# A change to a kernel

A Trainium2 kernel in raw Bass. Each change is traced through the code before it is run; then its result is given, and at the end why.

## The inputs

From the reference program:

~~~python
kernel_name = 'mk_gnn_preln_d4_gnn_r32_9e9c52'
~~~

The reference program's inputs, by name, type and shape:

~~~text
x: float32 [3125, 32]
src: int32 [103125]
dst: int32 [103125]
edge_attr_2: float32 [103125, 2]
edge_attr_3: float32 [103125, 3]
L0_gnn_w: float32 [4, 32, 32]
L0_gnn_fc_w: float32 [1, 64]
L0_gnn_fc_b: float32 [1]
L0_gnn_bias: float32 [32]
L1_gnn_W1_l: float32 [32, 64]
L1_gnn_b1: float32 [64]
L1_gnn_W1_r: float32 [32, 64]
L1_gnn_W2_l: float32 [64, 32]
L1_gnn_b2: float32 [32]
L1_gnn_W2_r: float32 [64, 32]
L2_gnn_g: float32 [32, 96]
L2_gnn_mu: float32 [3, 2]
L2_gnn_sigma: float32 [3, 2]
L2_gnn_root: float32 [32, 32]
L2_gnn_bias: float32 [32]
L3_gnn_stn1_w: float32 [125, 1, 64]
L3_gnn_stn1_b: float32 [64]
L3_gnn_stn2_w: float32 [125, 64, 64]
L3_gnn_stn2_b: float32 [64]
L3_gnn_stn3_w: float32 [64, 64]
L3_gnn_stn3_b: float32 [64]
L3_gnn_stn4_w: float32 [64, 3]
L3_gnn_stn4_b: float32 [3]
L3_gnn_conv_w: float32 [125, 32, 32]
L3_gnn_conv_b: float32 [32]
~~~

## The kernel

This version passes the check below. Parts that the changes do not touch are left out, as marked.

~~~python
from contextlib import ExitStack
import concourse.bass as bass
from concourse import mybir
F32 = mybir.dt.float32
I32 = mybir.dt.int32
BF16 = mybir.dt.bfloat16
ALU = mybir.AluOpType
ACT = mybir.ActivationFunctionType
AX = mybir.AxisListType
P = 128
N = 3125
E = 103125
NB = -(-N // P)
NP = NB * P
NH = NB + 1
HB = 13
STEPS = E // (HB * P) + 1
# ... lines 18 to 22 left out
GROUP = 16
HI = NB * 8
WIDE = NP // 4
# ... lines 26 to 35 left out
        self.per_tile = P // chunk
        self.tiles = self.blocks * block_tiles
# ... lines 38 to 43 left out
class Chain:
    def __init__(self, eng, sem):
        self.eng, self.sem, self.n = eng, sem, 0
    def step(self, ins):
        ins.then_inc(self.sem, 1)
        self.n += 1
        self.eng.wait_ge(self.sem, self.n)
    def put(self, ins):
        ins.then_inc(self.sem, 1)
        self.n += 1
# ... lines 54 to 74 left out
    at, done = whole * width, (whole * P + full * HB) * width
    sp.dma_start(tile[0:full, at:at + HB * width], flat[whole * P * width:done].rearrange("(p f) -> p f", p=full)).then_inc(loaded, 16)
    sp.dma_start(tile[full:full + 1, at:at + left * width], flat[done:E * width].rearrange("(p f) -> p f", p=1)).then_inc(loaded, 16)
def stage_setup(nc, g, ins):
    R = g.R
    with ExitStack() as c:
        sb = lambda name, shape, dt: c.enter_context(nc.sbuf_tensor(name, shape, dt))
        sem = lambda name: new_sem(nc, c, name)
        iota_i = sb("su_iota_i", [P, P], I32)
# ... lines 84 to 100 left out
        with nc.Block() as block:
            @block.gpsimd
            def _(pool):
                nc.gpsimd.iota(iota_i[:], [[1, P]], base=0, channel_multiplier=0).then_inc(iotas, 1)
# ... lines 105 to 112 left out
            def _(dve):
# ... lines 114 to 122 left out
                nc.vector.tensor_copy(g.iota_row[:], iota_i[:])
                ch.step(nc.vector.tensor_copy(g.pidx[:], pidx_i[:]))
                nc.vector.tensor_copy(g.digits[:], iota_i[:].unsqueeze(2).to_broadcast([P, P, HB]))
                nc.vector.tensor_scalar(g.minus_pidx[:], g.pidx[:], -1.0, None, ALU.mult)
                ch.step(nc.vector.tensor_copy(node_f[:], node_i[:]))
                nc.vector.tensor_scalar(g.valid[:], node_f[:, 0:NB], float(N), None, ALU.is_lt)
                nc.vector.tensor_copy(g.node_id[:], node_f[:, 0:NB])
                nc.vector.tensor_scalar(pg_i[:], pidx_i[:], R.shift, None, ALU.logical_shift_right)
                ch.step(nc.vector.tensor_scalar(cg_i[:], iota_i[:], R.shift, None, ALU.logical_shift_right))
                nc.vector.tensor_copy(g.sixteenth[:], pg_i[:])
# ... lines 133 to 136 left out
                nc.vector.tensor_scalar(R.mask[:], g.iota_row[:, 0:R.per_tile], g.sixteenth[:], None, ALU.is_equal)
                nc.vector.tensor_copy(g.ident_bf[:], g.ident[:])
                nc.vector.tensor_scalar(R.mask_t[:], cg_f[0:R.per_tile, :], g.pidx[0:R.per_tile, :], None, ALU.is_equal)
# ... lines 140 to 159 left out
def one_hot(nc, g, to, digit):
    shape = [P, to.shape[1], HB]
    return nc.vector.tensor_tensor(to[:], g.digits[:, 0:shape[1], :], digit.unsqueeze(1).to_broadcast(shape), ALU.is_equal)
def stage_histogram(nc, g):
    keys = ("src",)
    k, two = g.R.key, range(2)
    with ExitStack() as c:
        sb = lambda name, shape, dt: c.enter_context(nc.sbuf_tensor(name, shape, dt))
# ... lines 168 to 170 left out
        lo1 = [sb(f"hi_lo1_{i}", [P, P, HB], BF16) for i in two]
        hi1 = [sb(f"hi_hi1_{i}", [P, NH, HB], BF16) for i in two]
        count = c.enter_context(nc.psum_tensor("hi_count", [P, NH], F32))
        stored, steps, split = sem("hi_stored"), sem("hi_steps"), sem("hi_split")
        onehots, counted = sem("hi_onehots"), sem("hi_counted")
        with nc.Block() as block:
# ... lines 177 to 184 left out
            def _(dve):
# ... lines 186 to 193 left out
                def half(step, slot):
                    cols = bass.ds(step * HB, HB)
                    one_hot(nc, g, lo1[slot], g.lo[k][:, cols])
                    one_hot(nc, g, hi1[slot], g.hi[k][:, cols]).then_inc(onehots, 1)
# ... lines 198 to 206 left out
            def _(pe):
                nc.tensor.matmul(count[:], g.zero_bf[:], g.zero_bf[:, 0:NH], start=True, stop=False)
                with pe.Fori(0, STEPS // 2) as i:
                    for slot in two:
                        pe.wait_ge(onehots, i * 2 + (slot + 1))
                        for j in range(HB):
                            last = nc.tensor.matmul(count[:], lo1[slot][:, :, j], hi1[slot][:, :, j], start=False, stop=False)
                        last.then_inc(counted, 1)
                nc.tensor.matmul(count[:], g.zero_bf[:], g.zero_bf[:, 0:NH], start=False, stop=True).then_inc(counted, 1)
def stage_starts(nc, g, o):
    with ExitStack() as c:
        sb = lambda name, shape, dt: c.enter_context(nc.sbuf_tensor(f"{name}_{o.name}", shape, dt))
# ... lines 219 to 225 left out
        ps_in = c.enter_context(nc.psum_tensor(f"st_ps_in_{o.name}", [P, NB], F32))
        ps_tot = c.enter_context(nc.psum_tensor(f"st_ps_tot_{o.name}", [P, NB], F32))
        steps, needed, summed = sem("st_steps"), sem("st_needed"), sem("st_summed")
        with nc.Block() as block:
            @block.vector
            def _(dve):
# ... lines 232 to 235 left out
                ch.step(nc.vector.scalar_tensor_tensor(o.inv_degree[:], deg, 1.0, o.inv_degree[:], ALU.min, ALU.mult))
                ch.step(nc.vector.tensor_scalar(tmp_i[:], deg, float(o.chunk - 1), None, ALU.add))
                ch.step(nc.vector.tensor_scalar(tmp_i[:], tmp_i[:], o.shift, None, ALU.logical_shift_right))
                ch.step(nc.vector.tensor_copy(need[:], tmp_i[:]))
                ch.step(nc.vector.scalar_tensor_tensor(need[:], need[:], 0.0, g.valid[:], ALU.max, ALU.mult))
# ... lines 241 to 243 left out
                ch.step(nc.vector.tensor_tensor_scan(upto[:], g.ones[:, 0:NB], total[:], 0.0, ALU.mult, ALU.add))
# ... lines 245 to 247 left out
                ch.step(nc.vector.tensor_scalar(o.slot0[:, 0:NB], start[:], float(o.chunk), None, ALU.mult))
                ch.step(nc.vector.tensor_add(marked[:], start[:], need[:]))
                ch.step(nc.vector.tensor_scalar(marked[:], marked[:], -1.0, 0.0, ALU.add, ALU.max))
                ch.step(nc.vector.tensor_copy(o.last[:], marked[:]))
                ch.step(nc.vector.tensor_scalar(marked[:], need[:], 1.0, -PAD_START, ALU.min, ALU.mult))
                ch.step(nc.vector.tensor_scalar(marked[:], marked[:], PAD_START, None, ALU.add))
# ... lines 254 to 265 left out
def stage_sort(nc, g, o):
    W = o.words
    A = W - 1
    with ExitStack() as c:
        sb = lambda name, shape, dt: c.enter_context(nc.sbuf_tensor(f"so_{o.name}_{name}", shape, dt))
        ps = lambda name, shape: c.enter_context(nc.psum_tensor(f"so_{o.name}_{name}", shape, F32))
        sem = lambda name: new_sem(nc, c, f"so_{o.name}_{name}")
        two = range(2)
        row = [sb(f"row{i}", [P, P * HB], I32) for i in two]
# ... lines 275 to 277 left out
        lo1 = [sb(f"lo1{i}", [P, P, HB], BF16) for i in two]
        hi1 = [sb(f"hi1{i}", [P, NH, HB], BF16) for i in two]
        same = sb("same", [P, HB, P], BF16)
        rank = [sb(f"rank{i}", [P, HB], F32) for i in two]
        counts = sb("counts", [P, NH, HB + 1], F32)
# ... lines 283 to 286 left out
        part_i = sb("part_i", [P, HB], I32)
# ... lines 288 to 294 left out
        looks_read, placed, taken = sem("looks_read"), sem("placed"), sem("taken")
# ... lines 296 to 301 left out
        with nc.Block() as block:
# ... lines 303 to 322 left out
            def _(dve):
                ch = Chain(dve, steps)
                def digits(step, b, turn, first):
                    cols = bass.ds(step * HB, HB)
                    dve.wait_ge(row_in[b], turn * 16 + 16)
                    one_hot(nc, g, lo1[b], g.lo[o.key][:, cols])
                    one_hot(nc, g, hi1[b], g.hi[o.key][:, cols]).then_inc(onehots, 1)
                    keys = row[b][:].rearrange("p (e j) -> p e j", j=HB)
                    for j in range(HB):
                        last = nc.vector.scalar_tensor_tensor(same[:, j, :], keys[:, :, j], g.key_f[o.key][:, bass.ds(step * HB + j, 1)],
                                                              g.before[:], ALU.is_equal, ALU.mult, accum_out=rank[b][:, j:j + 1])
# ... lines 334 to 336 left out
                    nc.vector.tensor_copy(counts[:, :, 0], before)
                    ch.step(nc.vector.tensor_copy(counts[:, :, 1:HB + 1], ps_hist[b][:].rearrange("p j k -> p k j")))
                    flat = lambda t: t[:].rearrange("p k j -> p (k j)")
                    nc.vector.tensor_tensor_scan(flat(table[b]), flat(g.later), flat(counts), 0.0, ALU.mult, ALU.add).then_inc(tables, 1)
                    dve.wait_ge(tables, step + 1)
                def places(step, b, turn, first):
                    cols = bass.ds(step * HB, HB)
# ... lines 344 to 346 left out
                    ch.step(nc.vector.tensor_reduce(slot[:], pick[:], AX.X, ALU.add))
                    ch.step(nc.vector.tensor_add(slot_i[:], slot[:], rank[b][:]))
                    nc.vector.tensor_scalar(part_i[:], slot_i[:], P - 1, None, ALU.bitwise_and)
# ... lines 350 to 352 left out
                    nc.vector.scalar_tensor_tensor(place[b][:], part_i[:], float(o.tiles), tile_i[:], ALU.mult, ALU.add)
                    nc.vector.tensor_copy(rec[b][:, :, 0], g.key_i[o.other][:, cols])
                    nc.vector.tensor_copy(rec[b][:, :, 1:W].bitcast(F32),
                                          g.attr[o.attr][:, bass.ds(step * (HB * A), HB * A)].rearrange("p (j a) -> p j a", a=A)).then_inc(placed, 1)
                digits(0, 0, 0, True)
                digits(1, 1, 0, False)
                places(0, 0, 0, True)
                ch.restart()
                digits(2, 0, 1, False)
                places(1, 1, 0, True)
                with dve.Fori(1, half - 1) as i:
                    ch.restart()
                    for b in two:
                        digits(i * 2 + (b + 1), 1 - b, i + b, False)
                        places(i * 2 + b, b, i, False)
                ch.restart()
                digits(STEPS - 1, 1, half - 1, False)
# ... lines 370 to 372 left out
            def _(pe):
                def histograms(step, b):
                    pe.wait_ge(onehots, step + 1)
                    for j in range(HB):
                        last = nc.tensor.matmul(ps_hist[b][:, j, :], lo1[b][:, :, j], hi1[b][:, :, j], start=True, stop=True)
# ... lines 378 to 412 left out
            def _(pool):
                mark_first_chunks(pool, g, o, marked)
                bound = pool.to_reg(o.slots - 1)
                with pool.Fori(0, half) as i:
                    for b in two:
                        pool.wait_ge(placed, i * 2 + (b + 1))
                        pool.sem_inc(taken, 1)
# ... lines 420 to 432 left out
def stage_spread(nc, g, name, rows, width, marks, to, scattered=None, by_word=False):
    o = g.R
    per = o.chunks // P
    with ExitStack() as c:
        sb = lambda nm, shape: c.enter_context(nc.sbuf_tensor(f"{name}_{nm}", shape, F32))
        ps = lambda nm, shape: c.enter_context(nc.psum_tensor(f"{name}_{nm}", shape, F32))
# ... lines 439 to 446 left out
        goes_on_t, held_t, before = sb("goes_on_t", [width, P]), sb("held_t", [width, P + 1]), sb("before", [P, width])
# ... lines 448 to 453 left out
        with nc.Block() as block:
# ... lines 455 to 467 left out
            def _(dve):
                ch = Chain(dve, steps)
                dve.wait_ge(loaded, 32)
                ch.put(nc.vector.memset(held_t[:, 0:1], 0.0))
                ch.step(nc.vector.tensor_reduce(whole[:], keep[:], AX.X, ALU.min))
                ch.put(nc.vector.tensor_copy(goes_on[:], whole[:].to_broadcast([P, width])))
                for k in range(width):
                    ch.put(nc.vector.tensor_tensor_scan(spread[:, :, k], keep[:], marked[:, :, k], 0.0, ALU.mult, ALU.add))
# ... lines 476 to 479 left out
                nc.vector.tensor_tensor_scan(held_t[:, 1:P + 1], goes_on_t[:], ps_ends[:], 0.0, ALU.mult, ALU.add).then_inc(held, 1)
                dve.wait_ge(back, 1)
                ch.step(nc.vector.tensor_copy(before[:], ps_before[:]))
                for k in range(width):
                    nc.vector.tensor_tensor_scan(spread[:, :, k], keep[:], marked[:, :, k], before[:, k:k + 1],
                                                 ALU.mult, ALU.add).then_inc(spreads, 1)
# ... lines 486 to 492 left out
def collect_rows(pool, o, sums, to, got, blocks=range(NB)):
# ... lines 494 to 497 left out
def stage_collect(nc, g, name, o, sums, to, ahead=None):
# ... lines 499 to 507 left out
def stage_dense(nc, g, name, src, k, width, dst, weight_parts, collect=None):
    per = P // k
# ... lines 510 to 512 left out
    RING = 3
    blocks = lambda q: min(per, NB - q * per)
    with ExitStack() as c:
        sb = lambda nm, shape, dt=F32: c.enter_context(nc.sbuf_tensor(f"{name}_{nm}", shape, dt))
        sem = lambda nm: new_sem(nc, c, f"{name}_{nm}")
        wide = sb("wide", [per * k, per * width])
        cols = sb("cols", [per * k, groups, P])
        ps_t = [c.enter_context(nc.psum_tensor(f"{name}_ps_t{i}", [per * k, wave, P], F32)) for i in range(RING)]
        ps_o = [c.enter_context(nc.psum_tensor(f"{name}_ps_o{i}", [P, wave, per * width], F32)) for i in range(RING)]
        zeroed, loaded, turned, copied, done, taken = (
            sem(n) for n in ("zeroed", "loaded", "turned", "copied", "done", "taken"))
        with nc.Block() as block:
# ... lines 525 to 538 left out
            def _(dve):
                nc.vector.memset(wide[:], 0.0).then_inc(zeroed, 1)
                flat = dst[:].rearrange("p b w -> p (b w)")
                for n, qs in enumerate(waves):
# ... lines 543 to 551 left out
                    last.then_inc(taken, 1)
            @block.tensor
            def _(pe):
# ... lines 555 to 562 left out
                def products(n):
                    pe.wait_ge(copied, n + 1)
                    if n >= RING:
                        pe.wait_ge(taken, n - RING + 1)
                    for at, q in enumerate(waves[n]):
                        m = blocks(q)
                        last = nc.tensor.matmul(ps_o[n % RING][:, at, 0:m * width], cols[0:m * k, q, :], wide[0:m * k, 0:m * width],
# ... lines 570 to 579 left out
            def _(act):
                for n, qs in enumerate(waves):
                    act.wait_ge(turned, n + 1)
                    full = [q for q in qs if blocks(q) == per]
                    if full:
                        last = nc.scalar.copy(cols[:, full[0]:full[-1] + 1, :], ps_t[n % RING][:, 0:len(full), :])
                    if len(full) < len(qs):
                        words = blocks(qs[-1]) * k
                        last = nc.scalar.copy(cols[0:words, qs[-1], :], ps_t[n % RING][0:words, len(full), :])
                    last.then_inc(copied, 1)
def layernorm(ch, nc, g, t, out, act):
    b3 = lambda ap: ap.unsqueeze(2).to_broadcast([P, NB, F])
    ch.step(nc.vector.tensor_reduce(t.mean[:], g.x[:], AX.X, ALU.add))
    ch.step(nc.vector.tensor_scalar(t.mean[:], t.mean[:], 1.0 / F, None, ALU.mult))
    ch.step(nc.vector.tensor_sub(t.centred[:], g.x[:], b3(t.mean[:])))
    ch.step(nc.vector.tensor_mul(t.square[:], t.centred[:], t.centred[:]))
    ch.step(nc.vector.tensor_reduce(t.var[:], t.square[:], AX.X, ALU.add))
    ch.step(nc.vector.tensor_scalar(t.var[:], t.var[:], 1.0 / F, EPS_LN, ALU.mult, ALU.add))
# ... lines 598 to 602 left out
class NormBuffers:
    def __init__(self, nc, c, name):
        sb = lambda nm, shape: c.enter_context(nc.sbuf_tensor(f"{name}_{nm}", shape, F32))
# ... lines 606 to 609 left out
def stage_attention_inputs(nc, g, ins):
    with ExitStack() as c:
        sb = lambda name, shape, dt=F32: c.enter_context(nc.sbuf_tensor(name, shape, dt))
# ... lines 613 to 618 left out
        with nc.Block() as block:
# ... lines 620 to 632 left out
            def _(dve):
                ch = Chain(dve, steps)
                dve.wait_ge(loaded, 80)
                for half in range(2):
                    ch.step(nc.vector.tensor_mul(prod[:], w[:], fc[:, half * F:(half + 1) * F].unsqueeze(1).to_broadcast([F, 4, F])))
                    ch.step(nc.vector.tensor_reduce(g.att_w[:, half * 4:half * 4 + 4], prod[:], AX.X, ALU.add))
def stage_attention_tables(nc, g, ins):
    with ExitStack() as c:
        sb = lambda name, shape, dt=F32: c.enter_context(nc.sbuf_tensor(name, shape, dt))
        sem = lambda name: new_sem(nc, c, name)
        row = sb("a1_row", [P, NB, FAR])
        off = sb("a1_off", [P, NB])
        steps, made, stored = sem("a1_steps"), sem("a1_made"), sem("a1_stored")
        with nc.Block() as block:
# ... lines 647 to 652 left out
            def _(dve):
# ... lines 654 to 657 left out
                ch.step(nc.vector.tensor_scalar(off[:], g.valid[:], BIG, -BIG, ALU.mult, ALU.add))
                ch.step(nc.vector.tensor_add(row[:, :, F + 1:F + 5], g.att[:, :, 4:8], off[:].unsqueeze(2).to_broadcast([P, NB, 4])))
                dve.sem_inc(made, 1)
def stage_attention_spline(nc, g, weights, sums64):
    o = g.R
    C8, S, V = o.per_tile, o.chunk, o.vb
    W, parts = 4 * (F + 1), V // P
    with ExitStack() as c:
        sb = lambda name, shape, dt=F32: c.enter_context(nc.sbuf_tensor(f"at_{name}", shape, dt))
        sem = lambda name: new_sem(nc, c, f"at_{name}")
        two = range(2)
# ... lines 669 to 678 left out
        sums = sb("sums", [F + 1, 4, TB, C8])
# ... lines 680 to 682 left out
        both = sb("both", [F + 1, 4, 2, V])
        factor, decay = both[:, :, 0, :], both[:, :, 1, :]
        run = [sb(f"run{b}", [F + 1, 4, V]) for b in two]
        rows = [sb(f"rows{b}", [P, parts, W]) for b in two]
        bank = [c.enter_context(nc.psum_tensor(f"at_bank{k}", [P, 512], F32)) for k in range(8)]
# ... lines 688 to 698 left out
        steps, taken, terms = sem("steps"), sem("taken"), sem("terms")
# ... lines 700 to 708 left out
        with nc.Block() as block:
            @block.sync
            def _(sp):
# ... lines 712 to 724 left out
                def factors(n, b, turn):
                    cols = bass.ds(n * V, V)
# ... lines 727 to 729 left out
                    sp.dma_start(keep[b][:], o.keep[cols].rearrange("(a v) -> a v", a=1).to_broadcast([4, V])).then_inc(line_in[b], 16)
                    sp.wait_ge(made, n + 1)
                    sp.dma_start(g.factor[:, :, cols], pair[b][:]).then_inc(factors_out[b], 16)
                    sp.wait_ge(factors_out[b], turn * 16 + 16)
                    sp.dma_start(both[:], g.factor[:, :, cols].unsqueeze(0).to_broadcast([F + 1, 4, 2, V])).then_inc(factors_in, 16)
# ... lines 735 to 743 left out
            def _(pool):
                def gather(i, b, reused=True):
# ... lines 746 to 749 left out
                    pool.sem_inc(taken, 1)
# ... lines 751 to 808 left out
            def _(dve):
                dve.sem_inc(shifts, 1)
                ch = Chain(dve, steps)
                def join(n, b, first):
# ... lines 813 to 818 left out
                    for h in range(4):
                        ch.put(nc.vector.tensor_tensor_scan(run[b][:, h, :], decay[:, h, :],
                                                            sums[:, h, :, :].rearrange("f t c -> f (t c)"),
                                                            run[1 - b][:, h, V - 1:V], ALU.mult, ALU.add))
                    ch.wait()
                    dve.sem_inc(scanned, 1)
                def factors(n, b, turn):
                    dve.wait_ge(line_in[b], turn * 32 + 32)
                    ch.step(nc.vector.tensor_scalar(fade[b], keep[b][:], 1.0e38, -1.0e38, ALU.mult, ALU.add))
                    ch.step(nc.vector.tensor_tensor_scan(upto[b][:], fade[b], line[b], upto[1 - b][:, V - 1:V], ALU.add, ALU.max))
                    nc.vector.tensor_sub(line[b], line[b], upto[b][:]).then_inc(differences, 1)
                    ch.put(nc.vector.tensor_sub(fade[b][:, 0:1], upto[1 - b][:, V - 1:V], upto[b][:, 0:1]))
# ... lines 831 to 834 left out
                ch.put(nc.vector.memset(run[1][:], 0.0))
                ch.step(nc.vector.memset(upto[1][:], 0.0))
                sl.begin_vector(dve, ch)
                def one(n, b, turn, first=False, second=False):
# ... lines 839 to 841 left out
                    ch.step(nc.vector.scalar_tensor_tensor(leaky[:], score[:], 0.2, score[:], ALU.mult, ALU.max))
# ... lines 843 to 869 left out
            def _(act):
# ... lines 871 to 877 left out
                def store_rows(n, b, turn):
                    act.wait_ge(rows_turned, n + 2)
                    act.wait_ge(rows_out[b], turn * 16 + 16)
                    nc.scalar.copy(rows[b][:], ps_rows).then_inc(rows_copied, 1)
                    act.wait_ge(rows_copied, n + 2)
                    act.dma_start(g.att_sums[bass.ds(n * V, V), :].rearrange("(q p) w -> p q w", p=P), rows[b][:]).then_inc(rows_out[b], 16)
                def one(n, b, turn, first=False):
                    act.wait_ge(far_in[b], turn * (16 * TB) + 16 * TB)
                    act.wait_ge(turned, n + 1)
                    nc.scalar.copy(term[:], far[b][:, :, F + 1:F + 5]).then_inc(terms, 1)
# ... lines 888 to 894 left out
                    for k in two:
                        half = slice(k * (TB // 2), (k + 1) * (TB // 2))
                        last = nc.scalar.copy(sums[:, :, half, :].rearrange("f h t c -> f t h c"), ps_sum[k])
# ... lines 898 to 919 left out
def stage_attention_mean(nc, g, got, normed):
    with ExitStack() as c:
        weight = c.enter_context(nc.sbuf_tensor("am_weight", [P, NB, 4], F32))
        steps = new_sem(nc, c, "am_steps")
        with nc.Block() as block:
            @block.vector
            def _(dve):
# ... lines 927 to 930 left out
                ch.step(nc.vector.scalar_tensor_tensor(weight[:], g.degree[g.R.key][:, 0:NB].unsqueeze(2).to_broadcast([P, NB, 4]), 1.0,
                                                       weight[:], ALU.min, ALU.mult))
                ch.step(nc.vector.tensor_mul(normed[:].rearrange("p b (h f) -> p b h f", f=F), v[:, :, :, 0:F],
                                             weight[:].unsqueeze(3).to_broadcast([P, NB, 4, F])))
class Spline:
    def __init__(self, nc, c, g, name, fin, fout, sums, near=None, shared=None):
        o = g.R
        self.nc, self.g, self.o, self.fin, self.fout, self.sums = nc, g, o, fin, fout, sums
        self.near, self.shared = near, shared
        self.C8, self.V = o.per_tile, o.vb
# ... lines 941 to 953 left out
        sb = lambda nm, shape, dt=F32: c.enter_context(nc.sbuf_tensor(f"{name}_{nm}", shape, dt))
# ... lines 955 to 976 left out
        self.rows = sb("rows", [P, self.parts, fout])
# ... lines 978 to 985 left out
    def banks(self, c, name):
        ps = lambda nm, shape: c.enter_context(self.nc.psum_tensor(f"{name}_{nm}", shape, F32))
# ... lines 988 to 1003 left out
    def begin_vector(self, dve, ch):
        nc = self.nc
        ends = 3.0e38
        for k, (lo, hi) in enumerate(((ends, 0.0), (-ends, 0.0), (0.0, 0.0), (0.0, -ends), (0.0, ends))):
            nc.vector.memset(self.lows[:, k:k + 1], float(k - 1))
            nc.vector.memset(self.highs[:, k:k + 1], float(k + 1))
# ... lines 1010 to 1022 left out
    def points(self, dve, ch, m, b, turn, first=False):
# ... lines 1024 to 1026 left out
        if self.near is not None:
# ... lines 1028 to 1033 left out
            ch.step(nc.vector.tensor_scalar(self.pos[:], self.pos[:], 4.0, None, ALU.mult))
        else:
            ch.step(nc.vector.tensor_scalar(self.pos[:], pseudo, 4.0, None, ALU.mult))
# ... lines 1037 to 1042 left out
        ch.put(nc.vector.tensor_sub(up[:], x, wide(self.lows[:])))
        ch.step(nc.vector.tensor_sub(down[:], wide(self.highs[:]), x))
        ch.put(nc.vector.tensor_tensor(up[:], up[:], wide(self.floor[:]), ALU.max))
# ... lines 1046 to 1051 left out
        for k in range(2):
            if k == 1 or not first:
                dve.wait_ge(self.products, m * TB + (1 - (1 - k) * self.HT))
            ts = slice(k * self.HT, (k + 1) * self.HT)
# ... lines 1056 to 1063 left out
        if self.fin == 1:
            ch.step(nc.vector.tensor_scalar(far[:, :, 0], self.rec[b][:, :, 0], float(N), None, ALU.is_lt))
# ... lines 1066 to 1075 left out
    def scan(self, dve, ch, m):
# ... lines 1077 to 1080 left out
        nc.vector.tensor_tensor_scan(self.run[:], self.keep[:], self.ps_out[:], self.carry[:], ALU.mult, ALU.add).then_inc(self.scanned, 1)
# ... lines 1082 to 1093 left out
    def outer_products(self, pe, m, third=None):
        ring = len(self.ps_outer)
        for t in range(TB):
# ... lines 1097 to 1105 left out
            for r in range(self.RG):
                part = slice(r * self.KR, (r + 1) * self.KR)
# ... lines 1108 to 1144 left out
    def copy_products(self, act, m):
        act.wait_ge(self.made, m + 1)
        if self.fin == 1:
            act.wait_ge(self.products, m * TB + (TB + 1))
            for k, bank in enumerate(self.ps_outer):
                cols = slice(k * self.bank * self.C8, (k * self.bank + bank.shape[1]) * self.C8)
                last = self.nc.scalar.copy(self.outer[:, :, cols].rearrange("k f (t c) -> k t f c", c=self.C8), bank[:])
            last.then_inc(self.outers, 1)
            return
        for q in range(TB // self.BT):
            act.wait_ge(self.products, m * TB + (q * self.BT + self.BT + 1))
            cols = slice(q * self.BT * self.C8, (q + 1) * self.BT * self.C8)
            to = self.outer[:, :, cols].rearrange("k f (t r c) -> k t f r c", r=self.RG, c=self.CR)
            for r in range(self.RG):
                self.nc.scalar.copy(to[:, :, :, r, :], self.ps_outer[q % len(self.ps_outer)][r][:]).then_inc(self.outers, 1)
    def store_rows(self, act, m):
        act.wait_ge(self.turned, m + 2)
        act.wait_ge(self.out, m * 16 + 16)
        self.nc.scalar.copy(self.rows[:], self.ps_by_chunk[:]).then_inc(self.copied, 1)
# ... lines 1164 to 1169 left out
def stage_spline_gathered(nc, g, name, weights, fin, fout, sums, table, near):
    with ExitStack() as c:
        sl = Spline(nc, c, g, name, fin, fout, sums, near=near)
        sl.banks(c, name)
        steps, taken = new_sem(nc, c, f"{name}_steps"), new_sem(nc, c, f"{name}_taken")
# ... lines 1175 to 1177 left out
        with nc.Block() as block:
# ... lines 1179 to 1191 left out
            def _(pool):
                def gather(i, b):
                    pool.wait_ge(sl.loaded[b], i * sl.loads + sl.loads)
                    pool.sem_inc(taken, 1)
# ... lines 1196 to 1232 left out
                def step(n, nxt, turn):
                    sl.outer_products(pe, n)
                    if nxt is not None:
                        sl.near_shifts(pe, n + 1, nxt, turn)
                    sl.through_weights(pe, n)
                    sl.turn(pe, n)
# ... lines 1239 to 1251 left out
def stage_spline_ones(nc, g, name, weights, fin, fout, sums, scattered):
    with ExitStack() as c:
# ... lines 1254 to 1256 left out
        o, two = g.R, range(2)
        first, rest = range(min(2, sl.XS)), range(2, sl.XS)
        with nc.Block() as block:
# ... lines 1260 to 1277 left out
            def _(dve):
# ... lines 1279 to 1285 left out
                nc.vector.tensor_scalar(g.near[:, :, 0:4], g.att[:, :, 0:4], g.fc_b[:], None, ALU.add).then_inc(near_made, 1)
# ... lines 1287 to 1309 left out
            def _(act):
                sl.begin_scalar(act)
                sl.copy_products(act, 0)
                with act.Fori(1, o.blocks) as n:
                    sl.copy_products(act, n)
                    sl.store_rows(act, n - 1)
                sl.store_rows(act, o.blocks - 1)
                sl.end_scalar(act)
def stage_adjacency(nc, g, collect):
    o = g.R
    groups = o.tiles // GROUP
# ... lines 1321 to 1326 stand in the diff
        sem = lambda name: new_sem(nc, c, f"ad_{name}")
        two = range(2)
        rec = sb("rec", [P, o.tiles, o.words], I32)
# ... lines 1330 to 1342 stand in the diff
        out_low, out_high = sem("out_low"), sem("out_high")
        stored = [sem(f"stored{b}") for b in two]
        collected = rows_sem(nc, "ad_collected")
        with nc.Block() as block:
            @block.gpsimd
            def _(pool):
                nc.gpsimd.iota(iota_i[:], [[1, HI]], base=0, channel_multiplier=0).then_inc(iotas, 1)
                collect_rows(pool, *collect, collected)
            @block.sync
            def _(sp):
                sp.dma_start(rec[:].rearrange("p t w -> p (t w)"), o.rec.rearrange("(p t) w -> p (t w)", p=P)).then_inc(loaded, 16)
                sp.dma_start(node_f[:], g.near_chunk[4].rearrange("(g c) -> c g", c=P),
                             allow_slow_non_contiguous=True).then_inc(nodes_in, 16)
                for h in range(4):
                    sp.dma_start(g.near_rows.rearrange("(t h) c -> h t c", h=4)[h], g.near_chunk[h].rearrange("(t c) -> t c", c=o.per_tile)).then_inc(near_out, 16)
                for b in two:
                    sp.sem_inc(stored[b], 16)
                with sp.Fori(0, groups // 2) as i:
                    for b in two:
                        n = i * 2 + b
                        sp.wait_ge(out_low, n + 1)
                        sp.wait_ge(out_high, n + 1)
                        sp.dma_start(g.adjacent[bass.ds(n * P, P), :], by_chunk[b][:].rearrange("p k l -> p (k l)")).then_inc(stored[b], 16)
                for b in two:
                    sp.wait_ge(stored[b], 16 * (groups // 2) + 16)
                sp.wait_ge(near_out, 64)
            @block.vector
            def _(dve):
# ... lines 1371 to 1382 stand in the diff
                    nc.vector.tensor_tensor(lo1[b][:], digits[:], lo[:, cols].unsqueeze(1).to_broadcast(shape), ALU.is_equal)
                    for j in range(GROUP):
                        last = nc.vector.tensor_scalar(cell1[b][:, j, :], cells[:], cell[:, bass.ds(n * GROUP + j, 1)], None, ALU.is_equal)
                    last.then_inc(onehots, 1)
                def evacuate(n, b, turn):
                    dve.wait_ge(turned, n * 2 + 1)
                    dve.wait_ge(stored[b], turn * 16 + 16)
                    nc.vector.tensor_copy(by_chunk[b][:, 0:cut, :], ps_half[0][:, 0:cut, :]).then_inc(out_low, 1)
                for b in two:
                    one_hots(b, b)
                with dve.Fori(0, groups // 2 - 1) as i:
                    for b in two:
                        n = i * 2 + b
                        dve.wait_ge(counted, n * sets + sets)
                        one_hots(n + 2, b)
                        evacuate(n, b, i)
                for b in two:
                    evacuate(groups - 2 + b, b, groups // 2 - 1)
                dve.wait_ge(nodes_in, 16)
                nc.vector.tensor_copy(g.chunk_node[:], node_f[:])
            @block.tensor
            def _(pe):
                def products(n, b, first=False):
                    pe.wait_ge(onehots, n + 1)
# ... lines 1407 to 1415 stand in the diff
                        if h == 0:
                            pe.wait_ge(taken, n * sets + sets)
                        if not first:
                            pe.wait_ge(out, n)
                        for k in range(at, to):
                            last = nc.tensor.transpose(ps_half[h][:, k - at, :], counts[b][:, k, :], g.ident_bf[:])
                        last.then_inc(turned, 1)
                products(0, 0, first=True)
                products(1, 1)
                transposes(0, 0, first=True)
                with pe.Fori(0, groups // 2 - 1) as i:
                    for b in two:
                        products(i * 2 + (b + 2), b)
                        transposes(i * 2 + (b + 1), 1 - b)
                transposes(groups - 1, 1)
            @block.scalar
            def _(act):
                def copy_sets(n, b, first=False):
                    if not first:
                        act.wait_ge(turned, n * 2 - 2)
# ... lines 1436 to 1443 stand in the diff
                    nc.scalar.copy(by_chunk[b][:, cut:NB, :], ps_half[1][:, 0:NB - cut, :]).then_inc(out_high, 1)
                copy_sets(0, 0, first=True)
                copy_sets(1, 1, first=True)
                evacuate(0, 0, 0)
                with act.Fori(0, groups // 2 - 1) as i:
                    for b in two:
                        copy_sets(i * 2 + (b + 2), b)
                        evacuate(i * 2 + (b + 1), 1 - b, i + b)
                evacuate(groups - 1, 1, groups // 2 - 1)
class HeldCounts:
    def __init__(self, nc, c, g, name, groups):
        self.g, self.groups = g, list(groups)
        self.tile = c.enter_context(nc.sbuf_tensor(f"{name}_counts", [P, len(self.groups), NP], BF16))
# ... lines 1457 to 1460 left out
def stage_neighbours(nc, g, name, table, to, beside=None, degree=None, held=(), collect=None, scatter=None):
    o = g.R
    groups = o.tiles // GROUP
    RING = 4
    others = [n for n in range(groups) if not any(n in h.groups for h in held)]
    W, BANK = 3 * F + 1, 512
# ... lines 1467 to 1470 left out
    with ExitStack() as c:
        sb = lambda nm, shape, dt=F32: c.enter_context(nc.sbuf_tensor(f"{name}_{nm}", shape, dt))
# ... lines 1473 to 1475 left out
        rows = work[:, 0:groups * F].rearrange("p (n f) -> p n f", f=F)
        rest = work[:, groups * F:(groups + most) * F].rearrange("p (n f) -> p n f", f=F)
        sums = work[0:W, :]
        parts = sb("parts", [P, groups, W + 1], BF16)
        counts = [sb(f"counts{b}", [P, NP], BF16) for b in range(RING)]
        fold = sb("fold", [W, F + 1])
        ps_sum = [c.enter_context(nc.psum_tensor(f"{name}_ps_sum{k}", [P, BANK], F32)) for k in range(banks)]
        ps_fold = c.enter_context(nc.psum_tensor(f"{name}_ps_fold", [P, BANK], F32))
# ... lines 1484 to 1489 left out
        with nc.Block() as block:
# ... lines 1491 to 1501 left out
            def _(sp):
                if extra:
                    extra.load(sp)
                for m, n in enumerate(others):
                    if m >= RING:
                        sp.wait_ge(used, m - RING + 1)
                    sp.dma_start(counts[m % RING][:], g.adjacent[n * P:(n + 1) * P, :]).then_inc(counts_in[m % RING], 16)
            @block.vector
            def _(dve):
# ... lines 1511 to 1513 left out
                ch.put(nc.vector.memset(parts[:, :, 3 * F:], 1.0))
                ch.step(nc.vector.memset(fold[:], 0.0))
                for k in range(3):
                    ch.put(nc.vector.tensor_copy(fold[k * F:(k + 1) * F, 0:F], g.ident[k * F:(k + 1) * F, k * F:(k + 1) * F]))
# ... lines 1518 to 1530 left out
                for k in range(1, banks, 2):
                    cols = slice(k * BANK, min((k + 1) * BANK, NP))
                    dve.wait_ge(done, k + 1)
                    nc.vector.tensor_copy(sums[:, cols], ps_sum[k][0:W, 0:cols.stop - cols.start]).then_inc(copied_d, 1)
                for k, (at, end) in enumerate(((0, per_fold), (per_fold, NB))):
                    of = (ps_fold, ps_sum[0])[k][:, 0:(end - at) * (F + 1)].rearrange("p (b w) -> p b w", w=F + 1)
                    dve.wait_ge(folded, k + 1)
                    ch.put(nc.vector.tensor_copy(to[:, at:end, :], of[:, :, 0:F]))
                    if degree is not None:
                        ch.put(nc.vector.tensor_copy(degree[:, at:end], of[:, :, F]))
                ch.wait()
                if degree is not None:
# ... lines 1543 to 1545 left out
                    ch.step(nc.vector.scalar_tensor_tensor(inv[:], degree[:], 1.0, inv[:], ALU.min, ALU.mult))
            @block.tensor
            def _(pe):
                wave = 0
                for n in range(groups):
# ... lines 1551 to 1553 left out
                    if n in others:
                        m = others.index(n)
                        pe.wait_ge(counts_in[m % RING], 16 * (m // RING) + 16)
                        of = counts[m % RING]
# ... lines 1558 to 1562 left out
                    for k in range(banks):
                        cols = slice(k * BANK, min((k + 1) * BANK, NP))
                        last = nc.tensor.matmul(ps_sum[k][0:W, 0:cols.stop - cols.start], parts[:, n, 0:W], of[:, cols],
# ... lines 1566 to 1581 left out
            def _(act):
                if extra:
                    extra.scalar(act)
                for k in range(0, banks, 2):
                    cols = slice(k * BANK, min((k + 1) * BANK, NP))
                    act.wait_ge(done, k + 1)
                    nc.scalar.copy(sums[:, cols], ps_sum[k][0:W, 0:cols.stop - cols.start]).then_inc(copied_a, 1)
class EdgeWeights:
    def __init__(self, nc, c, g, ins):
        self.nc, self.g, self.ins = nc, g, ins
        self.mu_in, self.sigma_in = ins["L2_gnn_mu"], ins["L2_gnn_sigma"]
        sb = lambda nm, shape, dt=F32: c.enter_context(nc.sbuf_tensor(f"ew_{nm}", shape, dt))
        sem = lambda nm: new_sem(nc, c, f"ew_{nm}")
        self.mu, self.scale, self.diff = sb("mu", [P, 3, 2]), sb("scale", [P, 3, 2]), sb("diff", [P, STEPS * HB, 2])
        self.part_i, self.part_f = self.diff[:, :, 0].bitcast(I32), self.diff[:, :, 1]
# ... lines 1597 to 1602 left out
        last = (STEPS - 1) * HB
# ... lines 1604 to 1614 left out
    def vector(self, dve, ch):
        nc, g, scale, diff, b3 = self.nc, self.g, self.scale, self.diff, [P, STEPS * HB, 2]
        dve.wait_ge(self.edges_in, 48 * len(self.edges))
        ch.put(nc.vector.tensor_scalar(g.edge_src[:], self.src[:], float(N), None, ALU.min))
        ch.step(nc.vector.tensor_scalar(self.part_i, self.dst[:], 2, None, ALU.logical_shift_right))
        ch.step(nc.vector.tensor_copy(g.edge_row[:], self.part_i))
        ch.step(nc.vector.tensor_scalar(self.part_i, self.dst[:], 3, None, ALU.bitwise_and))
        ch.step(nc.vector.tensor_copy(self.part_f, self.part_i))
        for k in range(4):
            ch.put(nc.vector.tensor_scalar(g.edge_of4[:, :, k], self.part_f, float(k), None, ALU.is_equal))
        dve.wait_ge(self.loaded, 32)
        ch.step(nc.vector.tensor_mul(scale[:], scale[:], scale[:]))
        ch.step(nc.vector.tensor_scalar(scale[:], scale[:], 1e-15, None, ALU.add))
# ... lines 1628 to 1640 left out
def stage_messages(nc, g, name, table, to):
    half, two = STEPS // 2, range(2)
    COLS = WIDE // 2
    chunks = -(-WIDE // P)
    with ExitStack() as c:
        sb = lambda nm, shape, dt=F32: c.enter_context(nc.sbuf_tensor(f"{name}_{nm}", shape, dt))
        ps = lambda nm, shape: c.enter_context(nc.psum_tensor(f"{name}_{nm}", shape, F32))
        sem = lambda nm: new_sem(nc, c, f"{name}_{nm}")
        iota_i, iota = sb("iota_i", [P, WIDE], I32), sb("iota", [P, WIDE])
# ... lines 1650 to 1655 left out
        sums, turned_rows = sb("sums", [P, WIDE]), sb("turned_rows", [P, chunks, P])
# ... lines 1657 to 1659 left out
        iotas, steps, indexed, mixes, ready, summed, all_in, copied, turned, out, stored, taken = (
            sem(n) for n in ("iotas", "steps", "indexed", "mixes", "ready", "summed", "all_in", "copied", "turned", "out", "stored", "taken"))
        with nc.Block() as block:
            @block.gpsimd
            def _(pool):
                nc.gpsimd.iota(iota_i[:], [[1, WIDE]], base=0, channel_multiplier=0).then_inc(iotas, 1)
                with pool.Fori(0, half) as i:
                    for b in two:
                        pool.wait_ge(indexed, i * 2 + (b + 1))
                        pool.sem_inc(taken, 1)
# ... lines 1670 to 1673 left out
            def _(dve):
# ... lines 1675 to 1677 left out
                def one_hots(step, b):
                    for j in range(HB):
                        last = nc.vector.tensor_scalar(row1[b][:, j, :], iota[:], g.edge_row[:, bass.ds(step * HB + j, 1)], None, ALU.is_equal)
                    ch.put(last)
                def mix(step, b, turn):
                    cols = bass.ds(step * HB, HB)
                    dve.wait_ge(gathered[b], turn * (16 * HB) + 16 * HB)
                    rows3 = got[b][:].rearrange("p t (k f) -> p t k f", k=3)
                    ch.step(nc.vector.tensor_mul(rows3, rows3, g.edge_gauss[:, cols, :].unsqueeze(3).to_broadcast([P, HB, 3, F])))
# ... lines 1687 to 1689 left out
                    nc.vector.tensor_mul(of4[b][:], mixed[:].unsqueeze(2).to_broadcast(b4),
                                         g.edge_of4[:, cols, :].unsqueeze(3).to_broadcast(b4)).then_inc(ready, 1)
                for b in two:
                    index_of(b, b)
                ch.put(nc.vector.memset(zero[:], 0.0))
                dve.wait_ge(iotas, 1)
                ch.step(nc.vector.tensor_copy(iota[:], iota_i[:]))
# ... lines 1697 to 1718 left out
                ch.put(nc.vector.tensor_copy(turned_rows[:, 4:full, :], ps_turn[1][:, 0:full - 4, :]))
# ... lines 1720 to 1722 left out
            def _(pe):
# ... lines 1724 to 1737 left out
                for q in range(chunks):
                    cols = min(P, WIDE - q * P)
                    last = nc.tensor.transpose(ps_turn[q // 4][0:cols, q % 4, :], sums[:, q * P:q * P + cols], g.ident[:])
# ... lines 1741 to 1743 left out
            def _(act):
                for k in two:
                    act.wait_ge(all_in, k + 1)
                    nc.scalar.copy(sums[:, k * COLS:(k + 1) * COLS], ps_sum[k][:]).then_inc(copied, 1)
# ... lines 1748 to 1759 left out
def stage_nodes(nc, g, name, rows, work, stores=(), collect=None, ahead=None):
# ... lines 1761 to 1795 left out
def layers(nc, g, ins, out):
    bc = lambda ap, width: ap.unsqueeze(1).to_broadcast([P, NB, width])
    per_node = lambda ap, width: ap.unsqueeze(2).to_broadcast([P, NB, width])
    def elu(ch, act, to, tmp):
        ch.step(nc.vector.tensor_scalar(tmp, to, 0.0, None, ALU.min))
        act(tmp, ACT.Exp)
        ch.step(nc.vector.tensor_scalar(tmp, tmp, -1.0, None, ALU.add))
        ch.step(nc.vector.scalar_tensor_tensor(to, to, 0.0, tmp, ALU.max, ALU.add))
    def scope():
        c = ExitStack()
        return c, (lambda name, shape: c.enter_context(nc.sbuf_tensor(name, shape, F32)))
# ... lines 1807 to 1809 left out
    c, sb = scope()
# ... lines 1811 to 1828 left out
    with c0:
        g.into = sb0("into", [P, NB, F])
        c, sb = scope()
        with c:
            g.edge_src = c.enter_context(nc.sbuf_tensor("edge_src", [P, STEPS * HB], I32))
# ... lines 1834 to 1837 left out
            held = HeldCounts(nc, c1, g, "held", range(g.R.tiles // GROUP)[4::5][:14])
            c2, sb2 = scope()
            with c2:
# ... lines 1841 to 1844 left out
                def work(ch, rows, act, t):
                    ch.step(nc.vector.scalar_tensor_tensor(g.x[:], mean[:], 0.25, g.x[:], ALU.mult, ALU.add))
# ... lines 1847 to 1897 left out
        c, sb = scope()
# ... lines 1899 to 1927 left out
def build(nc, ins, out):
    g = Shared()
    g.R = Order("r", 16, 4, 37, TB)
    with ExitStack() as c:
        dram = lambda name, shape, dt=F32: nc.dram_tensor(name, shape, dt, kind="Internal").ap()
        sb = lambda name, shape, dt=F32: c.enter_context(nc.sbuf_tensor(name, shape, dt))
        g.pad_lo = {"src": dram("pad_lo_src", [EP], BF16)}
        g.pad = {"src": dram("pad_src", [EP], I32)}
        for o, key, other, attr in ((g.R, "src", "dst", "edge_attr_3"),):
# ... lines 1937 to 1940 left out
            o.mask = sb(f"mask_{o.name}", [P, o.per_tile])
# ... lines 1942 to 1945 left out
        V = g.R.chunks
        g.att_table, g.near_chunk = dram("att_table", [NP, FAR]), dram("near_chunk", [5, V])
        tall = 4 * g.R.tiles
        g.near_rows, g.top = dram("near_rows", [tall, g.R.per_tile]), dram("top", [tall, g.R.per_tile])
# ... lines 1950 to 1958 left out
        g.R.mask_t = sb("mask_t", [g.R.per_tile, P])
        g.iota_row, g.pidx, g.minus_pidx = sb("iota_row", [P, P]), sb("pidx", [P, 1]), sb("minus_pidx", [P, 1])
        g.ident, g.below, g.before = sb("ident", [P, P]), sb("below", [P, P]), sb("before", [P, P])
# ... lines 1962 to 1964 left out
        g.node_id, g.sixteenth = sb("node_id", [P, NB]), sb("sixteenth", [P, 1])
        g.ident_bf = sb("ident_bf", [P, P], BF16)
        g.chunk_node = sb("chunk_node", [P, g.R.tiles // GROUP], I32)
# ... lines 1968 to 1972 left out
        with ExitStack() as cs:
            sbs = lambda name, shape, dt=F32: cs.enter_context(nc.sbuf_tensor(name, shape, dt))
            cols = STEPS * HB
            g.key_f = {"src": sbs("key_f_src", [P, cols])}
            g.lo, g.hi = {"src": sbs("lo_src", [P, cols], BF16)}, {"src": sbs("hi_src", [P, cols], BF16)}
            g.attr = {"edge_attr_3": sbs("attr_3", [P, cols * 3])}
            g.key_i = {k: sbs(f"key_i_{k}", [P, cols], I32) for k in ("src", "dst")}
            g.later = sbs("later", [P, NH, HB + 1])
            g.digits = sbs("digits", [P, P, HB], BF16)
# ... lines 1982 to 2009 left out
~~~

## The check

Each version is built for the chip and then run in the instruction-level simulator with its race detector on. The run must end, and the outputs must be finite and agree with the reference within bounds. A version can fail by a data race, a semaphore race, a deadlock, NaN or inf, wrong values, a read of memory that it has not written, or a refusal by the build. The simulator fills memory that was never written with NaN and refuses most reads of bytes that still belong to an earlier tile.

## Change 1, to the kernel above

~~~diff
--- before.py
+++ after.py
@@ -1321,6 +1321,8 @@
     assert groups % 2 == 0 and o.per_tile * GROUP == P
     SET = 4
     sets = GROUP // SET
+    HALF, CH = 2, o.per_tile // 2
+    cells_of = NB * CH
     cut = 16
     with ExitStack() as c:
         sb = lambda name, shape, dt: c.enter_context(nc.sbuf_tensor(f"ad_{name}", shape, dt))
@@ -1330,13 +1332,14 @@
         part_i = sb("part_i", [P, o.tiles], I32)
         lo, cell = sb("lo", [P, o.tiles], BF16), sb("cell", [P, o.tiles], F32)
         iota_i = sb("iota_i", [P, HI], I32)
-        digits, cells = sb("digits", [P, P, GROUP], BF16), sb("cells", [P, HI], BF16)
+        digits, cells = sb("digits", [P, P, GROUP], BF16), sb("cells", [P, cells_of], BF16)
         node_f = sb("node_f", [P, groups], F32)
+        upper, quarter = sb("upper", [P, 1], F32), sb("quarter", [P, 1], F32)
         lo1 = [sb(f"lo1{b}", [P, P, GROUP], BF16) for b in two]
-        cell1 = [sb(f"cell1{b}", [P, GROUP, HI], BF16) for b in two]
+        cell1 = [sb(f"cell1{b}", [P, GROUP, cells_of], BF16) for b in two]
         counts = [sb(f"counts{b}", [P, NB, P], BF16) for b in two]
         by_chunk = [sb(f"by_chunk{b}", [P, NB, P], BF16) for b in two]
-        ps_set = [c.enter_context(nc.psum_tensor(f"ad_ps_set{k}", [P, SET, 256], F32)) for k in two]
+        ps_set = [c.enter_context(nc.psum_tensor(f"ad_ps_set{k}", [P, SET * HALF, P], F32)) for k in two]
         ps_half = [c.enter_context(nc.psum_tensor(f"ad_ps_half{k}", [P, 16, P], BF16)) for k in two]
         loaded, iotas, steps, nodes_in, near_out = sem("loaded"), sem("iotas"), sem("steps"), sem("nodes_in"), sem("near_out")
         onehots, counted, taken, turned = sem("onehots"), sem("counted"), sem("taken"), sem("turned")
@@ -1371,12 +1374,14 @@
                 ch = Chain(dve, steps)
                 dve.wait_ge(iotas, 1)
                 ch.put(nc.vector.tensor_copy(digits[:], iota_i[:, 0:P].unsqueeze(2).to_broadcast([P, P, GROUP])))
-                ch.put(nc.vector.tensor_copy(cells[:], iota_i[:]))
+                ch.put(nc.vector.tensor_copy(cells[:], iota_i[:, 0:cells_of]))
+                ch.step(nc.vector.tensor_scalar(upper[:], g.sixteenth[:], float(CH), float(CH), ALU.is_ge, ALU.mult))
+                ch.put(nc.vector.tensor_sub(quarter[:], g.sixteenth[:], upper[:]))
                 dve.wait_ge(loaded, 16)
                 ch.step(nc.vector.tensor_scalar(part_i[:], rec[:, :, 0], P - 1, None, ALU.bitwise_and))
                 ch.step(nc.vector.tensor_copy(lo[:], part_i[:]))
                 ch.step(nc.vector.tensor_scalar(part_i[:], rec[:, :, 0], 7, None, ALU.logical_shift_right))
-                ch.step(nc.vector.tensor_scalar(cell[:], part_i[:], float(o.per_tile), g.sixteenth[:], ALU.mult, ALU.add))
+                ch.step(nc.vector.tensor_scalar(cell[:], part_i[:], float(CH), quarter[:], ALU.mult, ALU.add))
                 def one_hots(n, b):
                     cols = bass.ds(n * GROUP, GROUP)
                     shape = [P, P, GROUP]
@@ -1407,9 +1412,12 @@
                     for k in range(sets):
                         if not (first and k < 2):
                             pe.wait_ge(taken, n * sets + (k - 1))
-                        for j in range(SET):
-                            last = nc.tensor.matmul(ps_set[k % 2][:, j, 0:HI], lo1[b][:, :, k * SET + j], cell1[b][:, k * SET + j, :],
-                                                    start=True, stop=True)
+                        for m in range(SET * HALF):
+                            r = m % HALF
+                            j = (m // HALF + r * (SET // 2)) % SET
+                            rows = slice(r * (P // HALF), (r + 1) * (P // HALF))
+                            last = nc.tensor.matmul(ps_set[k % 2][:, j * HALF + r, 0:cells_of], lo1[b][rows, :, k * SET + j],
+                                                    cell1[b][rows, k * SET + j, :], start=True, stop=True)
                         last.then_inc(counted, 1)
                 def transposes(n, b, first=False):
                     for h, (at, to, out) in enumerate(((0, cut, out_low), (cut, NB, out_high))):
@@ -1436,8 +1444,8 @@
                     for k in range(sets):
                         act.wait_ge(counted, n * sets + (k + 1))
                         cols = slice(k * SET * o.per_tile, (k + 1) * SET * o.per_tile)
-                        nc.scalar.copy(counts[b][:, :, cols].rearrange("p k (j c) -> p j k c", c=o.per_tile),
-                                       ps_set[k % 2][:, :, 0:HI].rearrange("p j (k c) -> p j k c", c=o.per_tile)).then_inc(taken, 1)
+                        nc.scalar.copy(counts[b][:, :, cols].rearrange("p k (j c) -> p j k c", c=CH),
+                                       ps_set[k % 2][:, :, 0:cells_of].rearrange("p j (k c) -> p j k c", c=CH)).then_inc(taken, 1)
                 def evacuate(n, b, turn):
                     act.wait_ge(turned, n * 2 + 2)
                     act.wait_ge(stored[b], turn * 16 + 16)
~~~

### Trace

1. The hunks, all in `stage_adjacency`.
- Hunk 1 adds `HALF = 2`, `CH = o.per_tile // 2` and `cells_of = NB * CH`.
- Hunk 2 narrows `cells` and `cell1` from `HI` to `cells_of` columns, adds SBUF tensors `upper` and `quarter` ([P,1] F32), and reshapes `ps_set[k]` from [P,4,256] to [P,8,128] F32.
- Hunk 3 (VectorE) narrows the `cells` copy, adds two instructions on `steps`, and computes `cell` from `CH` and `quarter`.
- Hunk 4 (TensorE) replaces 4 full-height matmuls per set with 8 half-height ones into slots `j*HALF + r` of `ps_set[k % 2]`. The wait on `taken` and the increment of `counted` stay.
- Hunk 5 (ScalarE) regroups the copy into `counts[b]` with `c=CH`.

2. Constants. N = 3125 gives NB = 25 and HI = 200. The assert `o.per_tile * GROUP == P` gives per_tile = 8, so CH = 4, cells_of = 100, sets = 4. `per_tile = P // chunk` gives chunk = 16, which agrees with `Order("r", 16, 4, 37, TB)`.

3. Space. `ps_set[k]` held 4 × 256 × 4 = 4096 bytes per partition and now holds 8 × 128 × 4 = 4096 bytes, two banks each. Each `cell1` drops from 6400 to 3200 bytes per partition, which outweighs the two new [P,1] tensors. No space refusal follows.

4. What does `g.sixteenth` hold? The printed line writes it from `pg_i`, which is `pidx_i >> R.shift`. It is compared with `g.iota_row[:, 0:R.per_tile]` to form `R.mask`, so it is p >> 4, with values 0..7. Any later write in setup lies in lines left out. Partitions 0–63 hold 0..3 and partitions 64–127 hold 4..7.

5. The new VectorE lines. `upper` = (sixteenth ≥ 4) × 4, and `quarter` = sixteenth − upper, values 0..3. Is `upper` read before it lands? It is written under `ch.step`, which waits on `steps` for count 3; that covers the two preceding `put`s too. Is `quarter` read early? Its `ch.put` raises n to 4, and the next `ch.step` (the `bitwise_and`) waits for 5, three steps before the `cell` line reads `quarter[:]`. Both inputs of `tensor_sub` start at partition 0 in SBUF. `iota_i[:, 0:100]` lies within the 200 columns written by the iota, behind `dve.wait_ge(iotas, 1)`. These orderings close.

6. Values of `cell`. `cell` = (key >> 7) × 4 + quarter. For blocks 0..24 the largest is 24 × 4 + 3 = 99, inside 100 columns and exact in BF16. A block of 25 or more gave 200 or more before and gives 100 or more now, so it matches no column in either version.

7. The matmul loop, m = 0..7, with r = m % 2, j = (m // 2 + 2r) % 4, slot = 2j + r. A slot is 512 bytes, so slots 0–3 share the first 2 KiB of `ps_set[k % 2]` (bank A) and slots 4–7 the second (bank B).
- m=0: r0, j0, slot 0, A
- m=1: r1, j2, slot 5, B
- m=2: r0, j1, slot 2, A
- m=3: r1, j3, slot 7, B
- m=4: r0, j2, slot 4, B
- m=5: r1, j0, slot 1, A
- m=6: r0, j3, slot 6, B
- m=7: r1, j1, slot 3, A

All eight slots are written once, columns 0:100 of 128, each inside one bank. Both operands start at partition 0 (r0) or 64 (r1), K = 64, output 128 partitions.

8. Do the `start=True` flags disturb neighbouring slots? The Trainium skill, "PSUM — Partial Sum Buffer", states that `first_mm` clears the written-bits of the bank and not the data. Every matmul here has `start=True, stop=True` and nothing accumulates, so earlier slots keep their values.

9. The ScalarE copy. The source becomes [p, 8 slots, 25, 4]. The destination `cols` spans 32 columns, split as `(j c)` with c = 4, giving [p, 8, 25, 4]. Slot 2j + r, column c lands at 8j + 4r + c, and 4r + c equals the old sixteenth index, so `counts` has the old layout. The copy reads only columns 0:100, all written in step 7. The values are unchanged if the matmuls land intact.

10. Semaphore counts. `counted` still rises once per set, on m=7; `taken` once per copy. For n=0, k=0 and 1 skip the wait, k=2 waits `taken` ≥ 1 before reusing `ps_set[0]`, k=3 waits ≥ 2. For n=1, k=0 waits 4 − 1 = 3, the copy of set 2, last reader of `ps_set[0]`. For the last n, k=3 waits 4n + 2, the copy of that group's k=1. The Trainium skill, "TensorE: Matmul & The Clock Gate", states that matmuls start and end in program order and that one increment on the last tile's matmul is sound, so `counted` on m=7 covers all eight. No deadlock or semaphore fault appears.

11. Do two different row tiles write one bank with nothing between them? r0 runs on array rows 0–63 and r1 on rows 64–127: two row tiles. The same TensorE page measures matmuls on different row groups starting about 4 ns apart and overlapping. The PSUM page states that different row tiles cannot access the same bank at once, that software must synchronise them, and that such writes into one bank × quadrant raised error 1004 at four or more fp32 columns. Every output here covers all four quadrants with 100 columns.
- The pairs (0,1), (2,3), (4,5), (6,7) use opposite banks, as do (1,2) and (5,6).
- m=3 (r1, slot 7) and m=4 (r0, slot 4) are adjacent, on different row tiles, and both in bank B. No wait stands between them; the only wait in the loop is `pe.wait_ge(taken, ...)` before m=0.
- Could m=4 be held back anyway? It shares rows with m=2 and can begin once m=2 has streamed, while m=3, which started just after m=2, is finishing. Start order alone does not put m=4's first write after m=3's last. Any gap is timing, and no semaphore or drain provides it.
- In bank A, m=2 (r0) and m=5 (r1) likewise have only queue order between them.
- Across sets, m=7 of set k and m=0 of set k+1 write different tensors.

The permutation separates most neighbours but leaves the switch at m=3/m=4 unsynchronised, in the very first set (n=0, k=0) and every set after it.

12. Weighing. Shapes, space, values, first reads and counts all close. Whether the build accepts K = 64 operands at partition 64 rests on builder code not printed; the start partitions are legal tile positions. The remaining fault is the pair of TensorE writes from different row tiles into bank B of `ps_set[0]` with no synchronisation, present in the instruction stream on every schedule. The forecast is a PSUM bank conflict reported as a data race at the first set of `products(0, 0)`, with a pass possible if queue order is accepted for that pair.

Verdict before the run: it fails with a data race (chance of passing: 36 in 100).

### Result

The version failed with a data race.

~~~text
PsumBankConflict: PSUM bank conflict (core 0): PE WRITE(ad_ps_set0) and the earlier PE WRITE(ad_ps_set0) both use PSUM bank 1, partitions 0-31, and nothing orders them: the earlier instruction is PE instruction #3886 and engine PE is only synchronized with PE instructions through #3882. PSUM collision: two Tensor Engine matmuls from different row tiles (stationary operands at SBUF partitions 64 and 0, tiling mode 64x128) write the same PSUM bank quadrant (partitions 0-127 and 0-127) without ordering. The PE array runs different row tiles of one tiling mode concurrently; on trn2 this is NRT error 1004 (PSUM_COLLISION) at 4 or more fp32 columns per matmul and silently wrong sums at 1-2 columns.
Prior Instruction I-2442 :  PE Matmult out=[dt.float32@ad_ps_set0_set+896:[[1024, 128], [1, 100]]] in=[dt.bfloat16@ad_cell10_set+102700:[[1600, 64], [1, 100]], dt.bfloat16@ad_lo10_set+131075:[[2048, 64], [16, 128]]] start_tensor_calc=True stop_tensor_calc=True tile_size=(64, 128) tile_position=(64, 0) 
Current Instruction I-2443 :  PE Matmult out=[dt.float32@ad_ps_set0_set+512:[[1024, 128], [1, 100]]] in=[dt.bfloat16@ad_cell10_set+200:[[1600, 64], [1, 100]], dt.bfloat16@ad_lo10_set+2:[[2048, 64], [16, 128]]] start_tensor_calc=True stop_tensor_calc=True tile_size=(64, 128) tile_position=(0, 0) 
~~~

## Trying a fix

Step 11 found this at m=3/m=4: the earlier write at `ad_ps_set0_set+896` is slot 7, position (64, 0); the current one at +512 is slot 4, position (0, 0). Slot `j * HALF + r` mixes both tiles in bank 1. A repair must give each row tile its own bank; the copy must follow.

~~~diff
--- before.py
+++ after.py
@@ -1417,5 +1417,5 @@
                             j = (m // HALF + r * (SET // 2)) % SET
                             rows = slice(r * (P // HALF), (r + 1) * (P // HALF))
-                            last = nc.tensor.matmul(ps_set[k % 2][:, j * HALF + r, 0:cells_of], lo1[b][rows, :, k * SET + j],
+                            last = nc.tensor.matmul(ps_set[k % 2][:, r * SET + j, 0:cells_of], lo1[b][rows, :, k * SET + j],
                                                     cell1[b][rows, k * SET + j, :], start=True, stop=True)
                         last.then_inc(counted, 1)
@@ -1445,6 +1445,9 @@
                         act.wait_ge(counted, n * sets + (k + 1))
                         cols = slice(k * SET * o.per_tile, (k + 1) * SET * o.per_tile)
-                        nc.scalar.copy(counts[b][:, :, cols].rearrange("p k (j c) -> p j k c", c=CH),
-                                       ps_set[k % 2][:, :, 0:cells_of].rearrange("p j (k c) -> p j k c", c=CH)).then_inc(taken, 1)
+                        to = counts[b][:, :, cols].rearrange("p k (j c) -> p j k c", c=o.per_tile)
+                        for r in range(HALF):
+                            last = nc.scalar.copy(to[:, :, :, r * CH:(r + 1) * CH],
+                                                  ps_set[k % 2][:, r * SET:(r + 1) * SET, 0:cells_of].rearrange("p j (k c) -> p j k c", c=CH))
+                        last.then_inc(taken, 1)
                 def evacuate(n, b, turn):
                     act.wait_ge(turned, n * 2 + 2)
~~~

Slots 0–3 now hold only row tile 0 and slots 4–7 only row tile 64, so no bank sees both tiles. Two copies put slot `r * SET + j` at column 8j + 4r + c, the old layout, and `taken` still rises once per set, on the second copy. Space is unchanged. The remaining risk is that `counted` on m=7 may not be taken to cover m=6 of the other row tile; in-order completion makes a pass likely. Chance of passing: 85 in 100.

The patched version passed the check.

The run confirms that `counted` on m=7 is accepted as covering both row tiles, and that the two copies give `counts` the right values; the patched version was not run on a chip. The patch cures the fault: each row tile owns one bank, with no wait added and the 64-row split kept. It gives up the single copy per set for two. A bank per row tile is one repair and not, as the try says, the only one: a wait on the completion of the earlier row tile's matmul, before the other row tile writes that bank, would order the pair too. The permutation of `j` stays, though bank separation no longer needs it.

## Why change 1 failed

The rule stands in the Trainium skill, "PSUM — Partial Sum Buffer": different row tiles must not access one PSUM bank at the same time, and software must keep them apart. The original full-height matmuls used all 128 rows, a single row tile, for which queue order suffices. A chip would be exposed: that page measured error 1004 from 4 fp32 columns, and these write 100. Whether this pair overlaps in time there was not measured.

The trace in hindsight. The forecast was right. Steps 7 and 11 decided it: the slot table and the pair m=3/m=4 hold against the message. The results settle step 12's two doubts: queue order is not accepted between writes of different row tiles of one tiling mode into one bank and quadrant, and the build takes 64-row operands at partition 64. The second pair named in step 11, m=2 and m=5 in bank A, was not reached; the patched version lacks it, since each row tile has its own bank. Step 4 rested partly on left-out setup lines for `g.sixteenth`; the patched version keeps the `upper` and `quarter` lines and passes.

To carry over. When a change splits a matmul into row tiles, compute the PSUM bank and the 32-partition quadrants of every output, and list which row tiles write each of them with no wait on the earlier matmul's completion in between. Alternating banks through issue order is not synchronisation; a bank per row tile removes the collision, and so does such a wait.
